# A change to a kernel

A Trainium2 kernel in raw Bass. Each change is traced through the code before it is run; then its result is given, and at the end why.

## The inputs

From the reference program:

~~~python
kernel_name = 'mk_perceiver_d1_seqx_r8_4116b9'
~~~

The reference program's inputs, by name, type and shape:

~~~text
x: float32 [4, 128, 128]
ctx_1024: float32 [4, 2048, 128]
mask_BxS2_bf1: bool [4, 2048]
L0_xattn_ln1_s: float32 [128]
L0_xattn_ln1_b: float32 [128]
L0_xattn_lnc_s: float32 [128]
L0_xattn_lnc_b: float32 [128]
L0_xattn_Wq: float32 [128, 1024]
L0_xattn_Wkv: float32 [128, 2048]
L0_xattn_null_kv: float32 [2, 64]
L0_xattn_Wo: float32 [1024, 128]
L0_xattn_lno_s: float32 [128]
L0_xattn_lno_b: float32 [128]
L0_attn_Wq: float32 [128, 128]
L0_attn_bq: float32 [128]
L0_attn_Wk: float32 [128, 128]
L0_attn_bk: float32 [128]
L0_attn_Wv: float32 [128, 128]
L0_attn_bv: float32 [128]
L0_attn_Wo: float32 [128, 128]
L0_attn_norm_w: float32 [8]
L0_ffn_ln_g: float32 [128]
L0_ffn_ln_b: float32 [128]
L0_ffn_attn_w: float32 [128, 128]
L0_ffn_attn_b: float32 [128]
L0_ffn_gate_w: float32 [128, 8]
L0_ffn_w1: float32 [8, 128, 512]
L0_ffn_b1: float32 [8, 512]
L0_ffn_w2: float32 [8, 512, 128]
L0_ffn_b2: float32 [8, 128]
L0_ffn_next_w: float32 [128, 128]
L0_ffn_next_b: float32 [128]
~~~

## The kernel

This version passes the check below. Parts that the changes do not touch are left out, as marked.

~~~python
from contextlib import ExitStack
import numpy as np
import concourse.bass as bass
from concourse import mybir
ALU = mybir.AluOpType
ACT = mybir.ActivationFunctionType
AX_X = mybir.AxisListType.X
F32 = mybir.dt.float32
F16 = mybir.dt.float16
U8 = mybir.dt.uint8
P = 128
B = 4
NCTX = 2048
JT = NCTX // P
NT = B * JT
H, DH = 16, 64
HT = H * DH // P
GH = 8
NG = B * H // GH
GW = GH * P
# ... lines 21 to 26 stand in the diff
E, FF = 8, 512
FT = FF // P
# ... lines 29 to 34 left out
R_BQKV, R_NEXTB, R_LNOS, R_LNOB, R_NW = 0, 3 * P, 4 * P, 5 * P, 6 * P
NROW = R_NW + D2
M_AW, M_NEXT, M_ATTN = 0, 4, 5
def build(nc, x, ctx_in, mask, Wq, Wkv, Wo, w1, w2, vectors, spread, squares, rope, out):
    with ExitStack() as ctx:
        def sb(name, shape, dt=F32):
            return ctx.enter_context(nc.sbuf_tensor(name, shape, dt))
        sems = {}
        def S(name):
            if name not in sems:
                sems[name] = ctx.enter_context(nc.semaphore(name))
            return sems[name]
        cx = sb("cx", [P, NT, P])
        ch = sb("ch", [P, NT, P], F16)
# ... lines 49 to 58 left out
        wvo = sb("wvo", [P, H, P + 1])
# ... lines 60 to 65 left out
        osum = cx[:, :, :].rearrange("p t d -> p (t d)")
# ... lines 67 to 82 left out
        xb = x_sb
# ... lines 84 to 86 left out
        ident = sb("ident", [P, P])
# ... lines 88 to 90 left out
        awT = sb("awT", [P, 4 * P])
        rowb = sb("rowb", [P, NROW])
        bqkv, nextb = rowb[:, R_BQKV:R_NEXTB], rowb[:, R_NEXTB:R_LNOS]
        lnos, lnob, nw = rowb[:, R_LNOS:R_LNOB], rowb[:, R_LNOB:R_NW], rowb[:, R_NW:NROW]
        late_w = sb("late_w", [P, 2, P])
        nextw, attnw = late_w[:, 0, :], late_w[:, 1, :]
        wm = sb("wm", [P, 3])
        rp = sb("rp", [P, 2 * D2])
        cosw = sb("cosw", [P, D2])
        sinw = sb("sinw", [P, D2])
        eps = sb("eps", [P, 5])
# ... lines 102 to 105 left out
        c0 = sb("c0", [P, P])
        stats = sb("stats", [P, JT, 6])
        stats2 = sb("stats2", [P, B, 6])
        mv = sb("mv", [P, JT, 2])
        mv2 = sb("mv2", [P, B, 2])
        sd = sb("sd", [P, JT])
        sd2 = sb("sd2", [P, B])
        rs = sb("rs", [P, JT])
        rs2 = sb("rs2", [P, B])
        sd3 = sb("sd3", [P, B])
        rs3 = sb("rs3", [P, B])
# ... lines 117 to 123 stand in the diff
        mall = sb("mall", [P, NHEADS], F16)
        pnull = sb("pnull", [P, NHEADS])
        ps = ctx.enter_context(nc.psum_tensor("ps", [P, 8, 512], F32))
        psf = ps[:, :, :].rearrange("p a n -> p (a n)")
        SC = [psf[:, 0:GW], psf[:, GW:2 * GW]]
# ... lines 129 to 165 stand in the diff
        hgh = arena[2][:, 0:1024].bitcast(F16)
        hgl = arena[2][:, 1024:2048].bitcast(F16)
        hb = ql[:, :].bitcast(F32)[:, 0:2048]
        hg = ql[:, :].bitcast(F32)[:, 2048:4096]
        yT = arena[0][:, 0:512]
# ... lines 171 to 176 stand in the diff
            return cols.rearrange("p (j o n) -> p o j n", o=2, n=P)
        UNITS = 2 * AHEAD
        QP = H // 2
# ... lines 180 to 191 left out
        T, V, A, G = nc.tensor, nc.vector, nc.scalar, nc.gpsimd
        @block.sync
        def _(sp):
# ... lines 195 to 217 left out
            sp.dma_start(late_w[:, :, :], squares[M_NEXT:M_ATTN + 1].rearrange("k p n -> p k n")).then_inc(S("late_in"), 16)
            sp.dma_start(rp[:, :], rope).then_inc(S("late_in"), 16)
            for b in range(1, B):
                sp.wait_ge(S("c_split"), b)
                rotate(b)
            sp.wait_ge(S("g_mm"), QP)
            sp.wait_ge(S("wvo_mm"), 2)
            sp.wait_ge(S("c0_mm"), 1)
            for k in range(4):
                if k:
                    sp.wait_ge(S("w_split"), k)
                if k < 2:
                    sp.dma_start(w_stage.rearrange("p (e f) -> p e f", e=4),
                                 w1[4 * k:4 * k + 4].rearrange("e d f -> d e f")).then_inc(S("w_in"), 16)
# ... lines 232 to 237 stand in the diff
            sp.wait_ge(S("stored"), 16)
        @block.gpsimd
        def _(gp):
            n = [0]
            def step(ins):
                n[0] += 1
                ins.then_inc(S("gp_step"), 1)
                gp.wait_ge(S("gp_step"), n[0])
# ... lines 246 to 276 left out
            for b in range(1, B):
# ... lines 278 to 282 left out
                gp.wait_ge(S(f"ctx_in{b}"), 16)
# ... lines 284 to 290 left out
                step(G.tensor_scalar(negmu, gp_sum[:, :, 0], -1.0 / P, 0.0, op0=ALU.mult, op1=ALU.add))
                step(G.tensor_tensor(xt, xt, negmu.unsqueeze(2).to_broadcast([P, JT, P]), ALU.add))
                step(G.tensor_tensor(gp_sq, xt, xt, ALU.mult))
# ... lines 294 to 300 stand in the diff
                step(G.tensor_tensor(clt, xt, cht, ALU.subtract))
                step(G.memset(clt[:, :, 0:1], 0.0))
                G.tensor_copy(cht[:, :, 0:1], mt_b.unsqueeze(2)).then_inc(S("c_split"), 1)
            gp.wait_ge(S("c_split"), B - 1)
            gp.wait_ge(S("g_mm"), QP)
            gp.wait_ge(S("wvo_mm"), 2)
            gp.wait_ge(S("c0_mm"), 1)
            for k in range(4):
                gp.wait_ge(S("w_in"), 16 * (k + 1))
                half = slice(4 * (k % 2), 4 * (k % 2) + 4)
                hi, lo = ((w1h, w1l) if k < 2 else (w2h, w2l))
                hi, lo = (w[:, half].rearrange("p e t n -> p (e t n)") for w in (hi, lo))
# ... lines 313 to 340 stand in the diff
            act.dma_start(wq, Wq).then_inc(S("wq_in"), 16)
            act.dma_start(wkv, Wkv).then_inc(S("wkv_in"), 16)
            act.dma_start(wo, Wo.rearrange("(t p) n -> p t n", p=P)).then_inc(S("wo_in"), 16)
            def root(name, dst, src, e, scale=1.0):
                act.wait_ge(S(name + "_var"), 1)
                A.activation(dst, src, ACT.Sqrt, bias=eps[:, e:e + 1], scale=scale).then_inc(S(name + "_sd"), 1)
            root("x", sd2[:, :], mv2[:, :, 1], 3, 1.0 + 1e-6)
            act.wait_ge(S("wqT_mm"), 1)
            A.activation(wqT, OB.rearrange("p (t n) -> p t n", t=HT), ACT.Copy).then_inc(S("wqT_ready"), 1)
            act.wait_ge(S("xnT_mm"), 1)
            A.activation(xnT, ps[:, 6, :], ACT.Identity, bias=col[:, V_LN1B:V_LN1B + 1],
                         scale=col[:, V_LN1S:V_LN1S + 1]).then_inc(S("xnT_ready"), 1)
            act.wait_ge(S("wkT_mm"), 1)
            A.activation(wkT.rearrange("p t d -> p (t d)"), SC[0], ACT.Copy, scale=QSCALE).then_inc(S("wkT_raw"), 1)
# ... lines 355 to 377 left out
            for what, k in opening:
# ... lines 379 to 384 left out
                elif what == "C":
                    act.wait_ge(S("c0_mm"), 1)
                    A.activation(c0[:, :], ps[:, 0, 0:P], ACT.Copy).then_inc(S("c0_ready"), 1)
                    A.activation(awT[:, :], ps[:, 1, :], ACT.Copy).then_inc(S("c0_ready"), 1)
                elif k % 2 and k >= 3:
                    row_to_slot(k // 2 - 1)
            def exps(s2, pr, with_row=False):
                act.wait_ge(S("qk"), pr * 2 + (s2 + 1))
                if not (isinstance(pr, int) and pr == 0):
                    act.wait_ge(S("pl_ready"), pr * 2 + (s2 - 1))
                A.activation(p32[:, s2, :], SC[s2], ACT.Exp).then_inc(S("p32_ready"), 1)
                if with_row:
                    row_to_slot(pr + (AHEAD - 1))
                if not (isinstance(pr, int) and pr == 0):
                    act.wait_ge(S("av"), pr * 2 + (s2 - 1))
# ... lines 400 to 447 stand in the diff
            for c in range(4):
                act.wait_ge(S("hb_ready"), c + 1)
                for dst in (hgh, hg):
                    A.activation(dst[:, c * 512:(c + 1) * 512], hb[:, c * 512:(c + 1) * 512], ACT.Gelu).then_inc(S("hg_ready"), 1)
            act.wait_ge(S("fo_ready"), 1)
            A.activation(fg, fo, ACT.Gelu).then_inc(S("fg_ready"), 1)
        @block.vector
        def _(dve):
            n = [0]
            def step(ins):
                n[0] += 1
                ins.then_inc(S("dve_step"), 1)
            def settle():
                dve.wait_ge(S("dve_step"), n[0])
# ... lines 462 to 472 stand in the diff
            def one_over(dst, src, name):
# ... lines 474 to 484 stand in the diff
            settle()
# ... lines 486 to 495 left out
            V.tensor_scalar(lmat[:, 1:P], dmat[:, 1:P], V_col(col, V_LNCS), None, op0=ALU.mult).then_inc(S("lmat"), 1)
            dve.wait_ge(S("mask_mm"), 1)
            V.tensor_copy(mcol[:, :], ps[:, 7, 0:NT]).then_inc(S("mask_col"), 1)
# ... lines 499 to 541 left out
                V.tensor_reduce(mx[:, m, half:half + 1], src, op=ALU.max, axis=AX_X, negate=True).then_inc(S("max_read"), 1)
            def head_max(h, m=0):
# ... lines 544 to 546 left out
                V.scalar_tensor_tensor(out=mall[:, bass.ds(h, 1)], in0=mt[:, :], scalar=SHIFT,
                                       in1=nneg[:, bass.ds(h, 1)], op0=ALU.add, op1=ALU.min).then_inc(S("m_ready"), 1)
# ... lines 549 to 554 left out
            V.tensor_tensor(xb[:, :, :], x_sb[:, :, :], lnob.unsqueeze(1).to_broadcast([P, B, P]),
                            ALU.add).then_inc(S("xb_ready"), 1)
            dve.sem_inc(S("sums_ready"), 1)
# ... lines 558 to 685 stand in the diff
            dve.wait_ge(S("z_mm"), 8)
            done(V.tensor_copy(zT, ps[:, 6, :]), "zT_ready")
# ... lines 688 to 728 left out
        def _(pe):
            def mm(o, a, b_, start=True, stop=True, **k):
                return T.matmul(o, a, b_, start=start, stop=stop, **k)
# ... lines 732 to 820 left out
            def qk(s2, pr):
                first = isinstance(pr, int) and pr == 0
# ... lines 823 to 832 left out
            def av(s2, pr, start=False, stop=False):
                pe.wait_ge(S("pl_ready"), pr * 2 + (s2 + 1))
                if start:
                    pe.wait_ge(S("sums_ready"), (pr >> 3) + 1)
# ... lines 837 to 844 left out
            def head_unit(pr, half):
                h = pr + AHEAD
                pe.wait_ge(S("max_read"), h * 2 + half)
# ... lines 848 to 864 stand in the diff
                pair(p1, p1 - 1, start=True)
                with pe.Fori(2, 8) as p:
                    pr = g * 8 + p
                    pair(pr, pr - 1)
                p8 = g * 8 + 8
# ... lines 870 to 914 stand in the diff
                b = hb_ // 2
# ... lines 916 to 937 stand in the diff
                        vcol = b * 512 + (q4 * 4 + j) * 32
# ... lines 939 to 950 stand in the diff
            for b in range(B):
                last = mm(ps[:, 0, b * P:(b + 1) * P], zT[:, b * P:(b + 1) * P], awT[:, 3 * P:4 * P])
# ... lines 953 to 991 left out
def _layout(inputs):
    def get(name):
        return np.ascontiguousarray(inputs[name])
# ... lines 995 to 1023 left out
~~~

## The check

Each version is built for the chip and then run in the instruction-level simulator with its race detector on. The run must end, and the outputs must be finite and agree with the reference within bounds. A version can fail by a data race, a semaphore race, a deadlock, NaN or inf, wrong values, a read of memory that it has not written, or a refusal by the build. The simulator fills memory that was never written with NaN and refuses most reads of bytes that still belong to an earlier tile. The race detector takes semaphore waits and drains, with what follows from them, as order. Queue order serves between TensorE's matmuls and transposes, except in the row-tile case below; on another engine it does not order a compute instruction's write after an earlier compute instruction's read, whatever the distance. It also counts as data races, when nothing orders them, two engines on one PSUM bank and 32-partition quadrant, reads included; two matmuls from different row tiles of one tiling mode into one bank and quadrant; and two Pool instructions in which different Q7 cores both read or both write the same 16 partitions, the cores being counted from each operand's start partition. A wait on an engine's compute instruction covers its earlier compute instructions. Most reads of SBUF or PSUM bytes last written under another tensor's name are refused, padding included.

## Change 1, to the kernel above

~~~diff
--- before.py
+++ after.py
@@ -21,6 +21,7 @@
 NHEADS = B * H
 PAIRS = NG * JT // 2
 AHEAD = 9
+LATE = NHEADS - AHEAD
 SHIFT = 60000.0
 QSCALE = H ** -0.5
 H2, D2 = 16, 8
@@ -117,7 +118,7 @@
         rmask = sb("rmask", [P, JT])
         nmr = sb("nmr", [P, JT])
         gp_col = sb("gp_col", [P, 4, JT])
-        mhalf = sb("mhalf", [P, JT])
+        mhalf = sb("mhalf", [P, DH])
         nneg = sb("nneg", [P, NHEADS])
         mx = sb("mx", [P, 2, 2])
         mt = sb("mt", [P, 1])
@@ -129,37 +130,33 @@
         OB = psf[:, 2 * GW:3 * GW]
         MB = psf[:, 3 * GW:4 * GW]
         arena = [t[:, :, :].rearrange("p t d -> p (t d)").bitcast(F32) for t in (ch, cl, cTh, cTl)]
-        zs = [arena[0][:, 0:2048], arena[0][:, 2048:4096], arena[2][:, 0:2048], arena[2][:, 2048:4096]]
-        zs = [t.rearrange("p (h n) -> p h n", h=H) for t in zs]
-        y_part = arena[3][:, 3456:3584]
-        y3 = arena[1][:, 0:512].rearrange("p (b n) -> p b n", b=B)
-        yh = arena[1][:, 512:1024].rearrange("p (b n) -> p b n", b=B)
-        x1 = arena[1][:, 1024:1536].rearrange("p (b n) -> p b n", b=B)
-        u = arena[1][:, 1536:2048].rearrange("p (b n) -> p b n", b=B)
-        x1u = arena[1][:, 2048:2560].rearrange("p (b n) -> p b n", b=B)
-        uT = arena[1][:, 2560:3072]
-        ident16 = arena[1][:, 3072:3072 + P // 2].bitcast(F16)
-        zT = arena[1][:, 3584:4096]
-        qk = arena[2][:, 0:1024]
-        val = arena[2][:, 1024:1536]
-        qk_sq = arena[2][:, 1536:2560]
-        cross = arena[2][:, 2560:3584]
-        qk3 = qk.rearrange("p (m d) -> p m d", d=D2)
-        cross3 = cross.rearrange("p (m d) -> p m d", d=D2)
+        zs = [a_[:, 0:2048].rearrange("p (h n) -> p h n", h=H) for a_ in (arena[0], arena[2])]
+        y3 = arena[0][:, 2048:2560].rearrange("p (b n) -> p b n", b=B)
+        yh = arena[0][:, 2560:3072].rearrange("p (b n) -> p b n", b=B)
+        x1 = arena[1][:, 0:512].rearrange("p (b n) -> p b n", b=B)
+        u = arena[1][:, 512:1024].rearrange("p (b n) -> p b n", b=B)
+        x1u = arena[1][:, 1024:1536].rearrange("p (b n) -> p b n", b=B)
+        uT = arena[1][:, 1536:2048]
+        ident16 = arena[1][:, 2048:2048 + P // 2].bitcast(F16)
+        zT = arena[1][:, 2112:2624]
+        y_part = arena[1][:, 2624:2752]
+        den = arena[1][:, 2752:2816]
+        rden = arena[1][:, 2816:2880]
+        qk = arena[2][:, 2048:3072]
         vz = arena[3][:, 0:2048]
+        cross = arena[3][:, 2048:2560]
+        qk_sq = arena[3][:, 2560:3072]
+        val = osum[:, 0:512]
+        qk_r = osum[:, 512:1536]
+        rms = osum[:, 1536:1664]
         lateh = ql[:, :].rearrange("p (a n) -> p a n", a=2)
         st = lateh[:, 0, :].rearrange("p (b s h c) -> p b s h c", b=B, s=2, h=H2)
         stT = lateh[:, 1, :].rearrange("p (b s g n) -> p b s g n", b=B, s=2, g=4)
-        qk_r = arena[3][:, 2048:3072]
-        rms = arena[3][:, 3072:3200]
-        rinv = arena[3][:, 3200:3328]
-        den = arena[3][:, 3328:3392]
-        rden = arena[3][:, 3392:3456]
         patt = qh[:, :].bitcast(F32).rearrange("p (s n) -> p s n", s=4)
         w3 = arena[1][:, 0:512].rearrange("p (b n) -> p b n", b=B)
         wh = arena[1][:, 512:1024].rearrange("p (b n) -> p b n", b=B)
-        x2 = arena[1][:, 1536:2048].rearrange("p (b n) -> p b n", b=B)
-        wnT = arena[1][:, 2560:3072]
+        x2 = arena[1][:, 3072:3584].rearrange("p (b n) -> p b n", b=B)
+        wnT = arena[1][:, 3584:4096]
         xaT = arena[0][:, 2048:2560]
         xah = arena[0][:, 2560:2816].bitcast(F16)
         xal = arena[0][:, 2816:3072].bitcast(F16)
@@ -171,6 +168,7 @@
         fo = arena[0][:, 512:1024].rearrange("p (b n) -> p b n", b=B)
         fg = arena[0][:, 1024:1536].rearrange("p (b n) -> p b n", b=B)
         fin = arena[0][:, 1536:2048].rearrange("p (b n) -> p b n", b=B)
+        ST_BANK = [4, 5, 5, 7]
         def by_parity(banks):
             return banks.rearrange("p (o j n) -> p o j n", o=2, n=P)
         def head_order(cols):
@@ -232,6 +230,12 @@
                 else:
                     sp.dma_start(w_stage.rearrange("p (a n) -> p a n", n=P),
                                  w2[4 * k - 8:4 * k - 4].rearrange("e (t p) n -> p (e t) n", p=P)).then_inc(S("w_in"), 16)
+            for n, (h0, h1) in enumerate(((0, 48), (48, 56))):
+                sp.wait_ge(S("sums_ready"), h1 // GH + 1)
+                if n:
+                    sp.wait_ge(S("den_in"), 16 * h0)
+                with sp.Fori(h0, h1) as h:
+                    sp.dma_start(den[:, bass.ds(h, 1)], osum[0:1, bass.ds(h * P, P)]).then_inc(S("den_in"), 16)
             o3 = out.rearrange("b t d -> t b d")
             sp.wait_ge(S("fin"), 1)
             sp.dma_start(o3, fin).then_inc(S("stored"), 16)
@@ -294,7 +298,7 @@
                 step(G.tensor_tensor(gp_sum, gp_sq[:, :, 0:DH], gp_sq[:, :, DH:P], ALU.add))
                 fold(gp_sum)
                 step(G.tensor_scalar(gp_col[:, 1, :], gp_sum[:, :, 0], 1.0 / P, 1e-6, op0=ALU.mult, op1=ALU.add))
-                step(G.tensor_tensor(gp_col[:, 2, :], gp_col[:, 1, :], mhalf[:, :], ALU.pow))
+                step(G.tensor_tensor(gp_col[:, 2, :], gp_col[:, 1, :], mhalf[:, 0:JT], ALU.pow))
                 step(G.tensor_tensor(gp_col[:, 3, :], gp_col[:, 2, :], mt_b, ALU.mult))
                 step(G.tensor_tensor(xt, xt, gp_col[:, 3, :].unsqueeze(2).to_broadcast([P, JT, P]), ALU.mult))
                 step(G.tensor_copy(cht, xt))
@@ -313,28 +317,59 @@
                 step(G.tensor_scalar(w_stage, w_stage, WSCALE, 0.0, op0=ALU.mult, op1=ALU.add))
                 step(G.tensor_copy(hi, w_stage))
                 G.tensor_tensor(lo, w_stage, hi, ALU.subtract).then_inc(S("w_split"), 1)
-            gp.wait_ge(S("sums_ready"), NG + 1)
+            gp.wait_ge(S("sums_ready"), 7)
             G.memset(vz, 0.0).then_inc(S("vz_clear"), 1)
-            gp.wait_ge(S("max_read"), 2 * NHEADS)
             G.memset(lateh[:, 0, :].bitcast(F32), 0.0).then_inc(S("st_clear"), 1)
             G.tensor_copy(ident16, ident[:, :]).then_inc(S("ident16"), 1)
-            for b in range(B // 2):
-                gp.wait_ge(S("zs_dve"), 2 * b + 2)
-                gp.wait_ge(S("zs_act"), 2 * b + 2)
-                for w in (8, 4, 2):
-                    step(G.tensor_tensor(zs[b][:, 0:w], zs[b][:, 0:w], zs[b][:, w:2 * w], ALU.add))
-                G.tensor_tensor(y3[:, b, :], zs[b][:, 0], zs[b][:, 1], ALU.add).then_inc(S("y_gp"), 1)
-            gp.wait_ge(S("rope_ready"), 1)
-            gp.wait_ge(S("qkv_ready"), 1)
-            G.tensor_tensor(cross3[:, :, 0::2], qk3[:, :, 1::2], sinw[:, 0::2].unsqueeze(1).to_broadcast([P, P, 4]),
-                            ALU.mult).then_inc(S("cross"), 1)
-            G.tensor_tensor(cross3[:, :, 1::2], qk3[:, :, 0::2], sinw[:, 1::2].unsqueeze(1).to_broadcast([P, P, 4]),
-                            ALU.mult).then_inc(S("cross"), 1)
-            for hb_ in range(1, 8, 2):
+            def sum_heads(n, b, heads, first):
+                gp.wait_ge(S("zs_read"), n)
+                w = heads // 2
+                while w > 1:
+                    step(G.tensor_tensor(zs[b % 2][:, first:first + w], zs[b % 2][:, first:first + w],
+                                         zs[b % 2][:, first + w:first + 2 * w], ALU.add))
+                    w //= 2
+                step(G.tensor_tensor(y3[:, b, :], zs[b % 2][:, first], zs[b % 2][:, first + 1], ALU.add))
+                G.tensor_tensor(y3[:, b, :], y3[:, b, :], c0[:, :], ALU.add).then_inc(S("y_gp"), 1)
+            def rsqrt(name, s_, dst, src, scale, e, w):
+                gp.wait_ge(S(name + "_var"), s_ + 1)
+                step(G.tensor_scalar(dst, src, scale, e, op0=ALU.mult, op1=ALU.add))
+                G.tensor_tensor(dst, dst, mhalf[:, 0:w], ALU.pow).then_inc(S(name + "_rs"), 1)
+            def norm_rs(name, s_, e):
+                rsqrt(name, s_, rs2[:, 2 * s_:2 * s_ + 2], mv2[:, 2 * s_:2 * s_ + 2, 1], 1.0, e, 2)
+            def cross_part(s_):
+                gp.wait_ge(S("rope_ready"), 1)
+                gp.wait_ge(S("qkv_ready"), s_ + 1)
+                c3 = cross.rearrange("p (m d) -> p m d", d=D2)
+                q3 = qk[:, s_ * 512:(s_ + 1) * 512].rearrange("p (m d) -> p m d", d=D2)
+                for k in range(2):
+                    G.tensor_tensor(c3[:, :, k::2], q3[:, :, 1 - k::2],
+                                    sinw[:, k::2].unsqueeze(1).to_broadcast([P, DH, 4]), ALU.mult).then_inc(S("cross"), 1)
+            def rms_rs(s_):
+                v = rms[:, s_ * DH:(s_ + 1) * DH]
+                rsqrt("rms", s_, v, v, 1.0 / D2, float(np.finfo(np.float32).eps), DH)
+            def causal_cut(hb_):
                 gp.wait_ge(S("squared"), hb_ + 1)
                 pv = patt[:, hb_ % 4, :].rearrange("p (h q) -> p h q", h=GH)
                 G.affine_select(out=pv, in_=pv, compare_op=ALU.is_ge, fill=0.0, base=0,
                                 pattern=[[0, GH], [1, P]], channel_multiplier=-1).then_inc(S("cut_gp"), 1)
+            sum_heads(4, 0, H, 0)
+            sum_heads(8, 1, H, 0)
+            norm_rs("y", 0, 1e-6)
+            norm_rs("x1", 0, 1e-5)
+            sum_heads(12, 2, H, 0)
+            sum_heads(14, 3, GH, 0)
+            cross_part(0)
+            rms_rs(0)
+            norm_rs("y", 1, 1e-6)
+            causal_cut(0)
+            norm_rs("x1", 1, 1e-5)
+            causal_cut(1)
+            causal_cut(2)
+            cross_part(1)
+            rms_rs(1)
+            causal_cut(3)
+            causal_cut(5)
+            causal_cut(7)
         @block.scalar
         def _(act):
             act.dma_start(x_sb[:, :, :], x.rearrange("b t d -> t b d")).then_inc(S("x_in"), 16)
@@ -400,48 +435,61 @@
                 A.activation(ph[:, s2, :], SC[s2], ACT.Exp).then_inc(S("ph_ready"), 1)
             exps(0, 0, True)
             exps(1, 0)
-            with act.Fori(1, NHEADS - AHEAD + 1) as pr:
+            with act.Fori(1, LATE + 1) as pr:
                 exps(0, pr, True)
-                exps(1, pr)
-            with act.Fori(NHEADS - AHEAD + 1, PAIRS) as pr:
-                exps(0, pr)
                 exps(1, pr)
             act.wait_ge(S("null_arg"), 1)
             A.activation(pnull[:, :], pnull[:, :], ACT.Exp).then_inc(S("pnull"), 1)
-            for g in range(NG):
-                act.wait_ge(S("rden"), g + 1)
-                for k in range(GH // 2, GH):
-                    last = A.activation(zs[g // 2][:, g % 2 * GH + k, :],
-                                        ps[:, 4 * (g % 2) + k // 2, k % 2 * (P + 1):k % 2 * (P + 1) + P], ACT.Copy,
-                                        scale=rden[:, g * GH + k:g * GH + k + 1])
-                last.then_inc(S("zs_act"), 1)
-            root("y", sd2[:, :], mv2[:, :, 1], 1)
-            root("x1", sd2[:, :], mv2[:, :, 1], 0)
-            act.wait_ge(S("uT_mm"), 1)
-            A.activation(uT, ps[:, 0, :], ACT.Copy).then_inc(S("uT_ready"), 1)
-            act.wait_ge(S("qkv_ready"), 1)
-            A.activation(qk_sq, qk, ACT.Square).then_inc(S("qk_squared"), 1)
-            root("rms", rinv, rms, 2, 1.0 / D2)
-            act.wait_ge(S("st_hi"), 1)
-            A.activation(st[:, :, 0, :, 2 * D2:3 * D2], st[:, :, 0, :, 0:D2], ACT.Copy).then_inc(S("st_copy"), 1)
-            A.activation(st[:, :, 1, :, D2:2 * D2], st[:, :, 1, :, 0:D2], ACT.Copy).then_inc(S("st_copy"), 1)
-            for b in range(1, B, 2):
+            def tokens_T(s_, bank):
+                act.wait_ge(S("uT_mm"), s_ + 1)
+                A.activation(uT[:, s_ * 2 * P:(s_ + 1) * 2 * P], ps[:, bank, 0:2 * P], ACT.Copy).then_inc(S("uT_ready"), 1)
+            def squares_of(s_):
+                act.wait_ge(S("qkv_ready"), s_ + 1)
+                A.activation(qk_sq, qk[:, s_ * 512:(s_ + 1) * 512], ACT.Square).then_inc(S("qk_squared"), 1)
+            def second_copies(s_):
+                act.wait_ge(S("st_hi"), s_ + 1)
+                b2 = slice(2 * s_, 2 * s_ + 2)
+                A.activation(st[:, b2, 0, :, 2 * D2:3 * D2], st[:, b2, 0, :, 0:D2], ACT.Copy).then_inc(S("st_copy"), 1)
+                A.activation(st[:, b2, 1, :, D2:2 * D2], st[:, b2, 1, :, 0:D2], ACT.Copy).then_inc(S("st_copy"), 1)
+            def parts_T(b):
                 act.wait_ge(S("stT_mm"), b + 1)
-                A.activation(stT[:, b].rearrange("p s g n -> p (s g n)"), ps[:, b, :].bitcast(F16),
+                A.activation(stT[:, b].rearrange("p s g n -> p (s g n)"), ps[:, ST_BANK[b], :].bitcast(F16),
                              ACT.Copy).then_inc(S(f"stT{b}"), 1)
-            act.wait_ge(S("val_ready"), 1)
-            act.wait_ge(S("vz_clear"), 1)
-            vz5 = vz.rearrange("p (b g x) -> p b g x", b=B, g=4)
-            v5 = val.rearrange("p (b n) -> p b n", b=B).rearrange("p b (g j d) -> p b g j d", g=4, d=D2)
-            for k in range(4):
-                A.activation(vz5[:, :, :, k * (32 + D2):k * (32 + D2) + D2], v5[:, :, :, k, :], ACT.Copy).then_inc(S("vz_ready"), 1)
-            act.wait_ge(S("wm_ready"), 1)
-            for hb_ in range(8):
+            def values(s_):
+                act.wait_ge(S("val_ready"), s_ + 1)
+                act.wait_ge(S("vz_clear"), 1)
+                vz5 = vz.rearrange("p (b g x) -> p b g x", b=B, g=4)
+                v5 = val.rearrange("p (b g j d) -> p b g j d", b=B, g=4, d=D2)
+                for k in range(4):
+                    A.activation(vz5[:, 2 * s_:2 * s_ + 2, :, k * (32 + D2):k * (32 + D2) + D2],
+                                 v5[:, 2 * s_:2 * s_ + 2, :, k, :], ACT.Copy).then_inc(S("vz_ready"), 1)
+            def square_pattern(hb_):
                 act.wait_ge(S("s2_mm"), hb_ + 1)
                 if hb_ >= 4:
                     act.wait_ge(S("z_mm"), hb_ - 3)
-                A.activation(patt[:, hb_ % 4, :], psf[:, (hb_ % 3) * GW:(hb_ % 3 + 1) * GW], ACT.Square,
-                             scale=wm[:, 2:3]).then_inc(S("squared"), 1)
+                A.activation(patt[:, hb_ % 4, :], SC[hb_ % 2], ACT.Square, scale=wm[:, 2:3]).then_inc(S("squared"), 1)
+            for pr in range(LATE + 1, PAIRS):
+                exps(0, pr)
+                if pr == PAIRS - 2:
+                    tokens_T(0, 6)
+                exps(1, pr)
+            squares_of(0)
+            second_copies(0)
+            parts_T(0)
+            parts_T(1)
+            act.wait_ge(S("wm_ready"), 1)
+            square_pattern(0)
+            values(0)
+            square_pattern(1)
+            tokens_T(1, 4)
+            square_pattern(2)
+            square_pattern(3)
+            squares_of(1)
+            second_copies(1)
+            parts_T(3)
+            values(1)
+            for hb_ in range(4, 8):
+                square_pattern(hb_)
             act.wait_ge(S("x2_var"), 1)
             A.activation(sd3[:, :], mv2[:, :, 1], ACT.Sqrt, bias=eps[:, 4:5], scale=1.0 + 1e-5).then_inc(S("wh_sd"), 1)
             root("x2", sd2[:, :], mv2[:, :, 1], 0)
@@ -462,11 +510,11 @@
             def done(ins, name, c=1):
                 ins.then_inc(S(name), 1)
                 dve.wait_ge(S(name), c)
-            def moments(src, name):
-                for t in range(B):
+            def moments(src, name, tiles=range(B)):
+                for t in tiles:
                     step(V.bn_stats(stats2[:, t, :], src[:, t, :]))
                 settle()
-                for t in range(B):
+                for t in tiles:
                     step(V.bn_aggr(mv2[:, t, :], stats2[:, t, :]))
                 settle()
                 dve.sem_inc(S(name + "_var"), 1)
@@ -474,11 +522,11 @@
                 dve.wait_ge(S(name + "_sd"), 1)
                 step(V.reciprocal(dst[:, :], src[:, :]))
                 settle()
-            def normalise(dst, src, r, ready):
-                for t in range(B):
+            def normalise(dst, src, r, ready, tiles=range(B)):
+                for t in tiles:
                     V.tensor_scalar(dst[:, t, :], src[:, t, :], mv2[:, t, 0:1], r[:, t:t + 1],
                                     op0=ALU.subtract, op1=ALU.mult).then_inc(S(ready), 1)
-                dve.wait_ge(S(ready), B)
+                dve.wait_ge(S(ready), tiles[-1] + 1)
             for i, e in enumerate((1e-5, 1e-6, float(np.finfo(np.float32).eps), 1e-11, 1e-10)):
                 step(V.memset(eps[:, i:i + 1], e))
             step(V.memset(qbias[:, :], 0.0))
@@ -558,128 +606,163 @@
             def lo_part(s2, pr):
                 dve.wait_ge(S("ph_ready"), pr * 2 + (s2 + 1))
                 V.tensor_tensor(pl[:, s2, :], p32[:, s2, :], ph[:, s2, :], ALU.subtract).then_inc(S("pl_ready"), 1)
-            def pair(pr, with_max=True, sums_of=None):
+            def scale_heads(n):
+                dve.wait_ge(S("zh_mm"), n + 1)
+                if n == 8:
+                    dve.wait_ge(S("y_gp"), 1)
+                if n == 12:
+                    dve.wait_ge(S("y_gp"), 2)
+                V.tensor_tensor(zs[n // 4 % 2][:, n % 4 * 4:n % 4 * 4 + 4], ps[:, 6 + n % 2, :].rearrange("p (h n) -> p h n", h=4),
+                                rden[:, 4 * n:4 * n + 4].unsqueeze(2).to_broadcast([P, 4, P]), ALU.mult).then_inc(S("zs_read"), 1)
+            def one_over_den(h0, h1, count):
+                if count:
+                    dve.wait_ge(S("den_in"), 16 * h1)
+                step(V.tensor_tensor(den[:, h0:h1], den[:, h0:h1], pnull[:, h0:h1], ALU.add))
+                settle()
+                step(V.reciprocal(rden[:, h0:h1], den[:, h0:h1]))
+                settle()
+            def two(s_):
+                return range(2 * s_, 2 * s_ + 2)
+            def out_norm(s_):
+                dve.wait_ge(S("y_gp"), 2 * s_ + 2)
+                moments(y3, "y", two(s_))
+                for t in two(s_):
+                    step(V.scalar_tensor_tensor(out=yh[:, t, :], in0=y3[:, t, :], scalar=mv2[:, t, 0:1], in1=lnos,
+                                                op0=ALU.subtract, op1=ALU.mult))
+            def residual(s_):
+                dve.wait_ge(S("y_rs"), s_ + 1)
+                settle()
+                for t in two(s_):
+                    step(V.scalar_tensor_tensor(out=x1[:, t, :], in0=yh[:, t, :], scalar=rs2[:, t:t + 1], in1=xb[:, t, :],
+                                                op0=ALU.mult, op1=ALU.add))
+                settle()
+                moments(x1, "x1", two(s_))
+            def next_norm(s_):
+                dve.wait_ge(S("x1_rs"), s_ + 1)
+                normalise(u, x1, rs2, "u_ready", two(s_))
+            def keep_sum(s_):
+                b2 = slice(2 * s_, 2 * s_ + 2)
+                step(V.tensor_tensor(x1u[:, b2], x1[:, b2], u[:, b2], ALU.add))
+            def rope_tables():
+                dve.wait_ge(S("late_in"), 2 * 16)
+                step(V.tensor_reduce(wm[:, 0:1], nw, op=ALU.max, axis=AX_X, apply_absolute_value=True))
+                settle()
+                step(V.tensor_scalar(wm[:, 0:1], wm[:, 0:1], 1e-18, None, op0=ALU.max))
+                settle()
+                step(V.reciprocal(wm[:, 1:2], wm[:, 0:1]))
+                done(V.tensor_scalar(wm[:, 2:3], wm[:, 0:1], wm[:, 0:1], 1.0 / D2, op0=ALU.mult, op1=ALU.mult), "wm_ready")
+                settle()
+                step(V.tensor_scalar(cosw[:, :], nw, wm[:, 1:2], None, op0=ALU.mult))
+                settle()
+                step(V.tensor_tensor(sinw[:, 0::2], rp[:, 8:16:2], cosw[:, 1::2], ALU.mult))
+                step(V.tensor_tensor(sinw[:, 1::2], rp[:, 9:16:2], cosw[:, 0::2], ALU.mult))
+                settle()
+                done(V.tensor_tensor(cosw[:, :], rp[:, 0:8], cosw[:, :], ALU.mult), "rope_ready")
+            def rotated(s_):
+                return qk_r[:, s_ * 512:(s_ + 1) * 512].rearrange("p (m d) -> p m d", d=D2)
+            def rope_cos(s_):
+                q = qk[:, s_ * 512:(s_ + 1) * 512]
+                dve.wait_ge(S("qkv_mm"), s_ + 1)
+                done(V.tensor_tensor(q.rearrange("p (b n) -> p b n", b=2), ps[:, 7, :].rearrange("p (b n) -> p b n", b=2),
+                                     bqkv[:, 0:2 * P].unsqueeze(1).to_broadcast([P, 2, 2 * P]), ALU.add), "qkv_ready", s_ + 1)
+                step(V.tensor_tensor(rotated(s_), q.rearrange("p (m d) -> p m d", d=D2),
+                                     cosw[:, :].unsqueeze(1).to_broadcast([P, DH, D2]), ALU.mult))
+            def rope_squares(s_):
+                dve.wait_ge(S("val_mm"), s_ + 1)
+                V.tensor_tensor(val[:, s_ * 2 * P:(s_ + 1) * 2 * P].rearrange("p (b n) -> p b n", b=2),
+                                ps[:, [6, 4][s_], 2 * P:4 * P].rearrange("p (b n) -> p b n", b=2),
+                                bqkv[:, 2 * P:3 * P].unsqueeze(1).to_broadcast([P, 2, P]), ALU.add).then_inc(S("val_ready"), 1)
+                dve.wait_ge(S("qk_squared"), s_ + 1)
+                V.tensor_reduce(rms[:, s_ * DH:(s_ + 1) * DH], qk_sq.rearrange("p (m d) -> p m d", d=D2), op=ALU.add,
+                                axis=AX_X).then_inc(S("rms_var"), 1)
+            def rope_parts(s_):
+                rr = rotated(s_)
+                dve.wait_ge(S("cross"), 2 * s_ + 2)
+                settle()
+                step(V.tensor_tensor(rr, rr, cross.rearrange("p (m d) -> p m d", d=D2), ALU.add))
+                dve.wait_ge(S("rms_rs"), s_ + 1)
+                settle()
+                step(V.tensor_tensor(rr, rr, rms[:, s_ * DH:(s_ + 1) * DH].unsqueeze(2).to_broadcast([P, DH, D2]), ALU.mult))
+                settle()
+                dve.wait_ge(S("st_clear"), 1)
+                b2 = slice(2 * s_, 2 * s_ + 2)
+                r5 = qk_r.rearrange("p (b s h d) -> p b s h d", b=B, s=2, h=H2)[:, b2]
+                s5 = st[:, b2]
+                done(V.tensor_copy(st.rearrange("p b s h c -> p (b s h) c")[:, s_ * DH:(s_ + 1) * DH, 0:D2], rr), "st_hi", s_ + 1)
+                V.tensor_tensor(s5[:, :, 0, :, D2:2 * D2], r5[:, :, 0], s5[:, :, 0, :, 0:D2], ALU.subtract).then_inc(S("st_lo"), 1)
+                V.tensor_tensor(s5[:, :, 1, :, 2 * D2:3 * D2], r5[:, :, 1], s5[:, :, 1, :, 0:D2], ALU.subtract).then_inc(S("st_lo"), 1)
+            def pair(pr, with_max=True, sums_of=None, scaled=None, mid=(), end=()):
                 h = pr + AHEAD
                 if with_max:
                     unit_max(h, 0, MB)
+                if scaled is not None:
+                    scale_heads(2 * scaled)
                 lo_part(0, pr)
+                for f, s_ in mid:
+                    f(s_)
                 if sums_of is not None:
                     dve.wait_ge(S("av"), sums_of * JT + JT)
                     V.tensor_copy(osum[:, bass.ds(sums_of * GW, GW)], OB).then_inc(S("sums_ready"), 1)
                 if with_max:
                     unit_max(h, 1, MB)
                     head_max(h)
+                if scaled is not None:
+                    scale_heads(2 * scaled + 1)
                 lo_part(1, pr)
+                for f, s_ in end:
+                    f(s_)
             pair(0)
             with dve.Fori(0, NG - 2) as g:
                 with dve.Fori(1, 8) as p:
                     pair(g * 8 + p)
                 pair(g * 8 + 8, sums_of=g)
-            g = NG - 2
-            for p in range(1, 8):
-                pair(g * 8 + p, with_max=p < 8 - 1)
-            pair(g * 8 + 8, with_max=False, sums_of=g)
-            with dve.Fori(8 * (NG - 1) + 1, PAIRS) as pr:
-                pair(pr, with_max=False)
+            for pr in range(8 * (NG - 2) + 1, LATE):
+                pair(pr)
             dve.wait_ge(S("m_ready"), NHEADS)
             done(V.tensor_tensor(pnull[:, :], mall[:, :], nneg[:, :], ALU.subtract), "null_arg")
+            dve.wait_ge(S("pnull"), 1)
+            one_over_den(0, 48, 1)
+            mids = {LATE + 5: [(out_norm, 0)], LATE + 6: [(next_norm, 0)], LATE + 8: [(rope_cos, 0)]}
+            ends = {LATE + 5: [(residual, 0)], LATE + 6: [(keep_sum, 0)]}
+            for pr in range(LATE, PAIRS):
+                pair(pr, with_max=False, sums_of=NG - 2 if pr == 8 * (NG - 1) else None,
+                     scaled=pr - LATE if pr < LATE + 7 else None, mid=mids.get(pr, ()), end=ends.get(pr, ()))
+                if pr == LATE + 2:
+                    rope_tables()
+                if pr == LATE + 3:
+                    one_over_den(48, 56, 2)
+            rope_squares(0)
             dve.wait_ge(S("av"), NG * JT)
             V.tensor_copy(osum[:, (NG - 1) * GW:NG * GW], OB).then_inc(S("sums_ready"), 1)
-            dve.wait_ge(S("pnull"), 1)
-            def spread_sum(b):
-                step(V.tensor_tensor(y3[:, b, :], y3[:, b, :], c0[:, :], ALU.add))
-                settle()
-                step(V.bn_stats(stats2[:, b, :], y3[:, b, :]))
-            for g in range(NG):
-                b = g // 2
-                dve.wait_ge(S("zh_mm"), g + 1)
-                set_ = ps[:, 4 * (g % 2):4 * (g % 2) + 4, 0:2 * (P + 1)].rearrange("p a (c n) -> p a c n", c=2)
-                dv = den[:, g * GH:(g + 1) * GH]
-                rv = rden[:, g * GH:(g + 1) * GH]
-                step(V.tensor_tensor(dv.rearrange("p (a c) -> p a c", c=2), set_[:, :, :, P],
-                                     pnull[:, g * GH:(g + 1) * GH].rearrange("p (a c) -> p a c", c=2), ALU.add))
-                settle()
-                step(V.reciprocal(rv, dv))
-                settle()
-                dve.sem_inc(S("rden"), 1)
-                zv = zs[b][:, g % 2 * GH:g % 2 * GH + GH // 2, :].rearrange("p (a c) n -> p a c n", c=2)
-                for c in range(2):
-                    rb = rv.rearrange("p (a c) -> p a c", c=2)[:, 0:2, c:c + 1].to_broadcast([P, 2, P])
-                    step(V.tensor_tensor(zv[:, :, c, :], set_[:, 0:2, c, 0:P], rb, ALU.mult))
-                settle()
-                dve.sem_inc(S("zs_dve"), 1)
-                if b >= B // 2:
-                    dve.wait_ge(S("zs_act"), g + 1)
-                    zg = zs[b][:, g % 2 * GH:(g % 2 + 1) * GH, :].rearrange("p h n -> p n h")
-                    if g % 2 == 0:
-                        step(V.tensor_reduce(y3[:, b, :], zg, op=ALU.add, axis=AX_X))
-                    else:
-                        step(V.tensor_reduce(y_part, zg, op=ALU.add, axis=AX_X))
-                        settle()
-                        step(V.tensor_tensor(y3[:, b, :], y3[:, b, :], y_part, ALU.add))
-                        settle()
-                        spread_sum(b)
-                if g in (5, 6):
-                    dve.wait_ge(S("y_gp"), g - 4)
-                    spread_sum(g - 5)
-            settle()
-            for t in range(B):
-                step(V.bn_aggr(mv2[:, t, :], stats2[:, t, :]))
-            settle()
-            dve.sem_inc(S("y_var"), 1)
-            for t in range(B):
-                step(V.scalar_tensor_tensor(out=yh[:, t, :], in0=y3[:, t, :], scalar=mv2[:, t, 0:1], in1=lnos,
-                                            op0=ALU.subtract, op1=ALU.mult))
-            one_over(rs2, sd2, "y")
-            for t in range(B):
-                step(V.scalar_tensor_tensor(out=x1[:, t, :], in0=yh[:, t, :], scalar=rs2[:, t:t + 1], in1=xb[:, t, :],
-                                            op0=ALU.mult, op1=ALU.add))
-            settle()
-            moments(x1, "x1")
-            one_over(rs2, sd2, "x1")
-            normalise(u, x1, rs2, "u_ready")
-            step(V.tensor_tensor(x1u, x1, u, ALU.add))
-            dve.wait_ge(S("late_in"), 2 * 16)
-            step(V.tensor_reduce(wm[:, 0:1], nw, op=ALU.max, axis=AX_X, apply_absolute_value=True))
-            settle()
-            step(V.tensor_scalar(wm[:, 0:1], wm[:, 0:1], 1e-18, None, op0=ALU.max))
-            settle()
-            step(V.reciprocal(wm[:, 1:2], wm[:, 0:1]))
-            done(V.tensor_scalar(wm[:, 2:3], wm[:, 0:1], wm[:, 0:1], 1.0 / D2, op0=ALU.mult, op1=ALU.mult), "wm_ready")
-            settle()
-            step(V.tensor_scalar(cosw[:, :], nw, wm[:, 1:2], None, op0=ALU.mult))
-            settle()
-            step(V.tensor_tensor(sinw[:, 0::2], rp[:, 8:16:2], cosw[:, 1::2], ALU.mult))
-            step(V.tensor_tensor(sinw[:, 1::2], rp[:, 9:16:2], cosw[:, 0::2], ALU.mult))
-            settle()
-            done(V.tensor_tensor(cosw[:, :], rp[:, 0:8], cosw[:, :], ALU.mult), "rope_ready")
-            dve.wait_ge(S("qkv_mm"), 1)
-            done(V.tensor_tensor(qk.rearrange("p (b n) -> p b n", b=B), ps[:, 1:5, 0:2 * P],
-                                 bqkv[:, 0:2 * P].unsqueeze(1).to_broadcast([P, B, 2 * P]), ALU.add), "qkv_ready")
-            rr = qk_r.rearrange("p (m d) -> p m d", d=D2)
-            step(V.tensor_tensor(rr, qk3, cosw[:, :].unsqueeze(1).to_broadcast([P, P, D2]), ALU.mult))
-            dve.wait_ge(S("qk_squared"), 1)
-            done(V.tensor_reduce(rms, qk_sq.rearrange("p (m d) -> p m d", d=D2), op=ALU.add, axis=AX_X), "rms_var")
-            dve.wait_ge(S("rms_sd"), 1)
-            step(V.reciprocal(rms, rinv))
-            dve.wait_ge(S("cross"), 2)
-            step(V.tensor_tensor(rr, rr, cross3, ALU.add))
-            settle()
-            step(V.tensor_tensor(rr, rr, rms.unsqueeze(2).to_broadcast([P, P, D2]), ALU.mult))
-            settle()
-            dve.wait_ge(S("st_clear"), 1)
-            r5 = qk_r.rearrange("p (b s h d) -> p b s h d", b=B, s=2, h=H2)
-            done(V.tensor_copy(st.rearrange("p b s h c -> p (b s h) c")[:, :, 0:D2], rr), "st_hi")
-            V.tensor_tensor(st[:, :, 0, :, D2:2 * D2], r5[:, :, 0], st[:, :, 0, :, 0:D2], ALU.subtract).then_inc(S("st_lo"), 1)
-            V.tensor_tensor(st[:, :, 1, :, 2 * D2:3 * D2], r5[:, :, 1], st[:, :, 1, :, 0:D2], ALU.subtract).then_inc(S("st_lo"), 1)
-            dve.wait_ge(S("val_mm"), 1)
-            V.tensor_tensor(val.rearrange("p (b n) -> p b n", b=B), ps[:, 5, :].rearrange("p (b n) -> p b n", b=B),
-                            bqkv[:, 2 * P:3 * P].unsqueeze(1).to_broadcast([P, B, P]), ALU.add).then_inc(S("val_ready"), 1)
-            for b in range(0, B, 2):
-                dve.wait_ge(S("stT_mm"), b + 1)
-                V.tensor_copy(stT[:, b].rearrange("p s g n -> p (s g n)"), ps[:, b, :].bitcast(F16)).then_inc(S(f"stT{b}"), 1)
+            rope_parts(0)
+            dve.wait_ge(S("zh_mm"), 15)
+            set_ = ps[:, 0:4, 0:2 * (P + 1)].rearrange("p a (c n) -> p a c n", c=2)
+            last8 = slice(NHEADS - GH, NHEADS)
+            step(V.tensor_copy(den[:, last8].rearrange("p (a c) -> p a c", c=2), set_[:, :, :, P]))
+            settle()
+            one_over_den(NHEADS - GH, NHEADS, 0)
+            zv = zs[1][:, GH:2 * GH].rearrange("p (a c) n -> p a c n", c=2)
+            for c in range(2):
+                rb = rden[:, last8].rearrange("p (a c) -> p a c", c=2)[:, :, c:c + 1].to_broadcast([P, 4, P])
+                step(V.tensor_tensor(zv[:, :, c, :], set_[:, :, c, 0:P], rb, ALU.mult))
+            settle()
+            dve.sem_inc(S("zs_last"), 1)
+            step(V.tensor_reduce(y_part, zs[1][:, GH:2 * GH].rearrange("p h n -> p n h"), op=ALU.add, axis=AX_X))
+            settle()
+            dve.wait_ge(S("y_gp"), B)
+            step(V.tensor_tensor(y3[:, B - 1, :], y3[:, B - 1, :], y_part, ALU.add))
+            settle()
+            out_norm(1)
+            residual(1)
+            next_norm(1)
+            keep_sum(1)
+            rope_cos(1)
+            rope_squares(1)
+            rope_parts(1)
+            dve.wait_ge(S("stT_mm"), 3)
+            V.tensor_copy(stT[:, 2].rearrange("p s g n -> p (s g n)"), ps[:, ST_BANK[2], :].bitcast(F16)).then_inc(S("stT2"), 1)
             dve.wait_ge(S("causal"), 1)
-            for hb_ in range(0, 8, 2):
+            for hb_ in (4, 6):
                 dve.wait_ge(S("squared"), hb_ + 1)
                 pv = patt[:, hb_ % 4, :].rearrange("p (h q) -> p h q", h=GH)
                 V.tensor_tensor(pv, pv, causal[:, :].unsqueeze(1).to_broadcast([P, GH, P]), ALU.mult).then_inc(S("cut_dve"), 1)
@@ -848,17 +931,51 @@
                 if half == 0:
                     pe.wait_ge(S("cT_ready"), (h >> 4) * 32 + 16)
                 max_unit(h, half, MB)
-            def pair(pr, prev, with_max=True, start=False, stop=False):
+            def late_work(n):
+                if n < 14:
+                    if n >= 2:
+                        pe.wait_ge(S("zs_read"), n - 1)
+                    else:
+                        pe.wait_ge(S("max_read"), 2 * NHEADS)
+                    if n == 12:
+                        pe.wait_ge(S("sums_ready"), NG)
+                    for k in range(4 * n, 4 * n + 4):
+                        last = mm(ps[:, 6 + n % 2, k % 4 * P:(k % 4 + 1) * P], osum[:, k * P:(k + 1) * P], wvo[:, k % H, 0:P])
+                    last.then_inc(S("zh_mm"), 1)
+                elif n == 14:
+                    pe.wait_ge(S("zs_read"), 13)
+                    tokens_T(0, 6)
+                elif n == 15:
+                    pe.wait_ge(S("zs_read"), 14)
+                    project(0, 6)
+            def tokens_T(s_, bank):
+                for b in range(2):
+                    pe.wait_ge(S("u_ready"), 2 * s_ + b + 1)
+                    last = T.transpose(ps[:, bank, b * P:(b + 1) * P], u[:, 2 * s_ + b, :], ident[:, :])
+                last.then_inc(S("uT_mm"), 1)
+            def project(s_, bank):
+                pe.wait_ge(S("uT_ready"), s_ + 1)
+                for b in range(2):
+                    last = mm(ps[:, 7, b * 2 * P:(b + 1) * 2 * P], uT[:, (2 * s_ + b) * P:(2 * s_ + b + 1) * P], awT[:, 0:2 * P])
+                last.then_inc(S("qkv_mm"), 1)
+                for b in range(2):
+                    last = mm(ps[:, bank, (2 + b) * P:(3 + b) * P], uT[:, (2 * s_ + b) * P:(2 * s_ + b + 1) * P], awT[:, 2 * P:3 * P])
+                last.then_inc(S("val_mm"), 1)
+            def pair(pr, prev, with_max=True, start=False, stop=False, late=None):
                 qk(0, pr)
                 if prev is not None:
                     av(0, prev, start=start)
                 if with_max:
                     head_unit(pr, 0)
+                if late is not None:
+                    late_work(2 * late)
                 qk(1, pr)
                 if prev is not None:
                     av(1, prev, stop=stop)
                 if with_max:
                     head_unit(pr, 1)
+                if late is not None:
+                    late_work(2 * late + 1)
             pair(0, None)
             with pe.Fori(0, NG - 2) as g:
                 p1 = g * 8 + 1
@@ -870,45 +987,23 @@
                 pe.wait_ge(S("row_ready"), p8 * 16 + 128)
                 pe.wait_ge(S("cT_ready"), (p8 >> 4) * 32 + 32)
                 pair(p8, p8 - 1, stop=True)
-            g = NG - 2
-            for p in range(1, 8):
-                pr = g * 8 + p
-                pair(pr, pr - 1, with_max=p < 7, start=p == 1)
-            pe.wait_ge(S("row_ready"), NHEADS * 16)
-            pair(8 * (NG - 1), 8 * (NG - 1) - 1, with_max=False, stop=True)
-            pair(8 * (NG - 1) + 1, 8 * (NG - 1), with_max=False, start=True)
-            with pe.Fori(8 * (NG - 1) + 2, PAIRS) as pr:
-                pair(pr, pr - 1, with_max=False)
+            for pr in range(8 * (NG - 2) + 1, PAIRS):
+                if pr == 8 * (NG - 1):
+                    pe.wait_ge(S("row_ready"), NHEADS * 16)
+                pair(pr, pr - 1, with_max=pr < LATE, start=pr % 8 == 1, stop=pr % 8 == 0,
+                     late=pr - LATE if pr >= LATE else None)
             av(0, PAIRS - 1)
             av(1, PAIRS - 1, stop=True)
             pe.wait_ge(S("sums_ready"), NG + 1)
-            for g in range(NG):
-                if g >= 2:
-                    pe.wait_ge(S("zs_dve"), g - 1)
-                    pe.wait_ge(S("zs_act"), g - 1)
-                for k in range(GH):
-                    last = mm(ps[:, 4 * (g % 2) + k // 2, k % 2 * (P + 1):(k % 2 + 1) * (P + 1)],
-                              osum[:, g * GW + k * P:g * GW + (k + 1) * P], wvo[:, g % 2 * GH + k, :])
-                last.then_inc(S("zh_mm"), 1)
-            for b in range(B):
-                pe.wait_ge(S("u_ready"), b + 1)
-                last = T.transpose(ps[:, 0, b * P:(b + 1) * P], u[:, b, :], ident[:, :])
-            last.then_inc(S("uT_mm"), 1)
-            pe.wait_ge(S("uT_ready"), 1)
-            for b in range(B):
-                last = mm(ps[:, 1 + b, 0:2 * P], uT[:, b * P:(b + 1) * P], awT[:, 0:2 * P])
-            last.then_inc(S("qkv_mm"), 1)
-            for b in range(B):
-                last = mm(ps[:, 5, b * P:(b + 1) * P], uT[:, b * P:(b + 1) * P], awT[:, 2 * P:3 * P])
-            last.then_inc(S("val_mm"), 1)
-            pe.wait_ge(S("st_lo"), 2)
-            pe.wait_ge(S("st_copy"), 2)
-            pe.wait_ge(S("ident16"), 1)
-            for b in range(B):
+            for k in range(GH):
+                last = mm(ps[:, k // 2, k % 2 * (P + 1):(k % 2 + 1) * (P + 1)],
+                          osum[:, (NHEADS - GH + k) * P:(NHEADS - GH + k + 1) * P], wvo[:, GH + k, :])
+            last.then_inc(S("zh_mm"), 1)
+            def parts_T(b):
                 for s_ in range(2):
                     for q4 in range(4):
                         at = (s_ * 4 + q4) * P
-                        last = T.transpose(ps[:, b, :].bitcast(F16)[:, at:at + P],
+                        last = T.transpose(ps[:, ST_BANK[b], :].bitcast(F16)[:, at:at + P],
                                            st[:, b, s_, 4 * q4:4 * q4 + 4, :].rearrange("p h c -> p (h c)"), ident16)
                 last.then_inc(S("stT_mm"), 1)
             def scores2(hb_):
@@ -916,22 +1011,24 @@
                 if hb_ % 2 == 0:
                     pe.wait_ge(S(f"stT{b}"), 1)
                 if hb_ == 0:
-                    pe.wait_ge(S("stT1"), 1)
-                if hb_ == 1:
-                    pe.wait_ge(S("stT2"), 1)
-                    pe.wait_ge(S("stT3"), 1)
-                if hb_ >= 3:
-                    pe.wait_ge(S("squared"), hb_ - 2)
+                    pe.wait_ge(S("zs_last"), 1)
+                if hb_ >= 2:
+                    pe.wait_ge(S("squared"), hb_ - 1)
                 for q4 in range(4):
                     for jl in range(2):
                         j = hb_ % 2 * 2 + jl
                         r = slice(32 * j, 32 * j + 32)
-                        last = mm(ps[:, hb_ % 3 * 2 + jl, q4 * P:(q4 + 1) * P], stT[r, b, 1, q4, :], stT[r, b, 0, q4, :],
+                        last = mm(ps[:, hb_ % 2 * 2 + jl, q4 * P:(q4 + 1) * P], stT[r, b, 1, q4, :], stT[r, b, 0, q4, :],
                                   tile_position=(32 * j, 0))
                 last.then_inc(S("s2_mm"), 1)
             def weighted(hb_):
                 b, half = hb_ // 2, hb_ % 2
-                pe.wait_ge(S("cut_gp" if half else "cut_dve"), b + 1)
+                if hb_ in (4, 6):
+                    pe.wait_ge(S("cut_dve"), hb_ // 2 - 1)
+                else:
+                    pe.wait_ge(S("cut_gp"), {0: 1, 1: 2, 2: 3, 3: 4, 5: 5, 7: 6}[hb_])
+                if half == 0:
+                    pe.wait_ge(S("vz_ready"), 4 * (b // 2 + 1))
                 for jl in range(2):
                     for q4 in range(4):
                         j = 2 * half + jl
@@ -939,12 +1036,30 @@
                         last = mm(ps[32 * q4:32 * q4 + 32, 6, b * P:(b + 1) * P], vz[:, vcol:vcol + 32],
                                   patt[:, hb_ % 4, (jl * 4 + q4) * P:(jl * 4 + q4 + 1) * P], start=j == 0, stop=j == 3)
                 last.then_inc(S("z_mm"), 1)
-            for hb_ in range(8):
+            pe.wait_ge(S("st_lo"), 2)
+            pe.wait_ge(S("st_copy"), 2)
+            pe.wait_ge(S("ident16"), 1)
+            parts_T(0)
+            parts_T(1)
+            scores2(0)
+            scores2(1)
+            scores2(2)
+            weighted(0)
+            tokens_T(1, 4)
+            scores2(3)
+            weighted(1)
+            project(1, 4)
+            weighted(2)
+            weighted(3)
+            pe.wait_ge(S("st_lo"), 4)
+            pe.wait_ge(S("st_copy"), 4)
+            parts_T(2)
+            parts_T(3)
+            scores2(4)
+            scores2(5)
+            for hb_ in (6, 7):
                 scores2(hb_)
-                if hb_ == 2:
-                    pe.wait_ge(S("vz_ready"), 4)
-                if hb_ >= 2:
-                    weighted(hb_ - 2)
+                weighted(hb_ - 2)
             weighted(6)
             weighted(7)
             pe.wait_ge(S("zT_ready"), 1)
~~~

### Trace

1. Hunks in order.
- Constants: `LATE` = 64 - 9 = 55; `mhalf` grows from 16 to 64 columns.
- Views: two `zs`, `y3`/`yh` in `arena[0]`, `x1`..`rden` in `arena[1]`, `qk` in `arena[2]`, `vz`/`cross`/`qk_sq` in `arena[3]`, `val`/`qk_r`/`rms` in `osum`; `ST_BANK` = [4,5,5,7].
- SP: 56 DMAs move row 0 of `osum` into `den`, on `den_in`.
- Pool: clears move earlier (wait 7 instead of `NG + 1`, and the `max_read` wait goes); head sums, pow-based rsqrt, cross, causal cuts.
- ACT: the late pairs become static, with interleaved work split over `s_` = 0, 1.
- DVE: `scale_heads`, half-batch norms and rope, last eight heads apart.
- PE: `late_work` in banks 6 and 7; tail reordered; scores in banks 0-3.

2. Do the early views hit live context? Each arena has 4096 fp32 columns, 1024 per batch. Pairs 48..63 are groups 6 and 7, batch 3, columns 3072:4096. Everything written during those pairs ends at or below 3072: `yh` 3072, `rden` 2880, `qk` 3072, `qk_sq` 3072. `x2` and `wnT` use 3072:4096 of `arena[1]`, but only after the pairs. No overlap.

3. Pool's clears now wait for `sums_ready` 7. The initial increment plus groups 0..5 gives 7, and the DVE copy waits on `av` 96, so batches 0..2 are consumed. `vz` is batches 0,1. `lateh[:, 0]` is the first half of `ql`. By head order that would be heads 0..31; the layout of `ql` is in omitted lines. `ident16` at 2048:2112 is batch 2, free.

4. `den` DMAs. The first loop needs `sums_ready` 48/8+1 = 7, the second 8 after `den_in` 768. DVE waits 16*48 = 768 and later 896. Could an in-flight DMA of the second batch fill the first count? SP holds it with `sp.wait_ge(S("den_in"), 16 * h0)`, so 768 means all 48 are complete. Source [1,128], destination [128,1]: 128 elements each, partition taken from dim 0. Whether the builder wants equal shapes is not shown.

5. Entry into the late phase. DVE finishes pair 54 (`h` = 63), posts `null_arg`, then waits `pnull`. ACT runs exps(·,55) before it: it needs `qk` 112, `pl_ready` 110, `av` 110. PE pair 55: `qk(0)`, `av(0,54)`, late 0 (waits `max_read` 128, complete), `qk(1)`, `av(1,54)`. None needs DVE beyond pair 54, so no cycle.

6. Late heads. n=0,1 at pair 55, n=12,13 at pair 61. n=2 waits `zs_read` 1, n=3 waits 2, so bank 6+n%2 is read before it is rewritten. Heads 0..47 are covered by the `av` start wait of 7; n=12 waits `sums_ready` 8, given in pair 56. That copy waits `av` 112, from `av(1,55)`, whose `pl_ready` 112 comes from pair 55. Closed.

7. `zs` reuse: n=8 returns to `zs[0]` under `y_gp` 1, n=12 to `zs[1]` under `y_gp` 2. Pool posts both before `norm_rs("y", 0)`. Pair 60: `out_norm` waits `y_gp` 2, from `zs_read` 8 at pair 58. `residual` waits `y_rs` 1, `next_norm` in pair 61 waits `x1_rs` 1; Pool has nothing blocking between. `sum_heads(14, 3, GH, 0)` reads slots 0..7, while the last heads use 8..15.

8. Pair 62: late 14 waits `zs_read` 13 and `u_ready` 2; ACT copies bank 6 between its exps. Late 15 waits `zs_read` 14 and `uT_ready` 1, then writes bank 7 and bank 6 columns 256:512. DVE `rope_cos(0)` in pair 63 waits `qkv_mm` 1. `val`, `qk_r`, `rms` overwrite heads 0..12 of `osum`; PE read them by `zh_mm` 14, and the DMAs ended by `den_in` 896.

9. The same-engine write-after-read on DVE and Pool. The Trainium skill's Vector page says that the drain is no visibility fence between dependent instructions. `moments` settles between stats and aggregate, and `residual` settles before reading `yh` and before `moments(x1)`. Pool's `rs2` rewrite follows `x1_var`, after DVE's settled reads. Pool's second `cross` follows `qkv_ready` 2; ACT's second `qk_sq` write does too, after DVE's first reduction.

10. Banks 0..3. PE waits `sums_ready` 9 before the last heads; DVE has then waited on the last `ph_ready`. `scores2(0)` waits `zs_last`, issued after `settle()` on the PSUM reads. Banks by trip: hb 0 uses 0,1 with row tiles 0,1; hb 1 uses 2,3 with tiles 2,3; hb 2 reuses 0,1 with `squared` 1. Each bank keeps one row tile, which answers the PSUM page's different-row-tile collision warning.

11. Banks 4..7. Bank 4: `parts_T(0)` is read before `stT0`, then tokens and values of half 1. Bank 5: part 1 is read before `stT1` (waited in `scores2(2)`), then part 2. Bank 7: half 1 of qkv is read before `st_lo` 4, then part 3. Bank 6: half-0 values are read before `sums_ready` 9; afterwards, until DVE copies it to `zT`, only `weighted` writes there, each batch complete before the next batch's start. Within a batch each `q4` writes its own 32-partition quadrant, and a start clears accumulate bits only in the quadrants it writes, so the bits cleared by a start spoil no open group.

12. Tail cycle search. Pool order: y1, cut 0, x1 1, cut 1, cut 2, cross 1, rms 1, cut 3. `weighted(0)` needs cut 0, after `y_var` 2; DVE reaches that from `zh_mm` 15 alone. `tokens_T(1)` needs `u_ready` 4, which needs `x1_rs` 2, after cut 0 (`squared` 1). `scores2(3)` needs `squared` 2, before ACT's token copy. `weighted(1)` needs cut 1. `project(1)` follows and feeds `qkv_ready` 2. `weighted(3)` needs cut 3, after `rms_rs(1)`, which needs `qk_squared` 2, after square 3, whose scores are already issued. No cycle.

13. Counts: `cut_gp` order 0,1,2,3,5,7 matches the table 1..6; `cut_dve` gives 1 and 2 for hb 4 and 6. `vz_ready` is 4 then 8. `scores2(4)` takes `stT2`, `scores2(6)` takes `stT3`. `square_pattern(4)` waits `z_mm` 1. All reachable.

14. Values: eps 1e-6, 1e-5 and fp32 eps match the old `root` columns. Batch 3 gets `c0` once in Pool, then `y_part`. Pow already runs on Pool with `mhalf`; its fill is in omitted lines, so columns 16..63 are not visibly initialised. `c0` reaches Pool through ACT's `ph_ready`, DVE and `zs_read`.

15. Weighing: no fault follows from the printed lines. The riskiest new access is the `den` DMA out of `osum` with the later overwrite by `qk_r`, closed by `dve.wait_ge(S("den_in"), 16 * h1)`. Residual risk lies in the DMA shapes, the `mhalf` fill and the `ql` layout. The forecast is a pass.

Verdict before the run: it passes the check (chance of passing: 72 in 100).

### Result

The version passed the check.

## Why change 1 passed

A near version failed with a data race:

~~~text
RaceCondition: Single-core race (core 0)
READ(ch) without proper synchronization with prior op WRITE(ch) which is Pool instruction #137, but this READ is only synchronized with Pool instructions through #132.
Prior Instruction I-408 :  PL TensorTensor wait:S[gp_step]>=98 out=[dt.float32@ch_set+2176:[[4096, 128], [1, 128]]] in=[dt.float32@ch_set+2176:[[4096, 128], [1, 128]], dt.float32@c0_set:[[128, 128], [1, 128]]] op=AluOpType.add  update:S[y_gp]++1
Current Instruction I-1220 : DVE BNStats out=[dt.float32@stats2_set+6:[[24, 128], [1, 6]]] in=[dt.float32@ch_set+2176:[[4096, 128], [1, 128]]]  update:S[dve_step]++1
~~~

From that version to this one:

~~~diff
--- before.py
+++ after.py
@@ -625,4 +625,5 @@
                 return range(2 * s_, 2 * s_ + 2)
             def out_norm(s_):
+                dve.wait_ge(S("y_gp"), 2 * s_ + 2)
                 moments(y3, "y", two(s_))
                 for t in two(s_):
~~~

It could most easily break where DVE takes batch 1's head sum from Pool. `out_norm(0)` sits in `mids` at `LATE + 5`, pair 60. Before it, DVE's only wait on this semaphore is the one for `n == 8`, `y_gp` 1, in pair 59. The wait for `n == 12`, `y_gp` 2, comes in pair 61, too late. In this version `dve.wait_ge(S("y_gp"), 2 * s_ + 2)` gives `y_gp` 2 before `moments(y3, "y", two(s_))`.

The near version lacks only that line. Its message names Pool's add of `c0` at `ch_set+2176` (2048 + 128, so `y3[:, 1, :]`), which updates `y_gp`, and DVE's BNStats reading the same bytes into `stats2_set+6`, batch 1. The read was ordered only through Pool #132, and the write is #137. `sum_heads(8, 1, H, 0)` issues five instructions: three folds, the final head add and the `c0` add. So #132 is batch 0's increment and #137 is batch 1's.

The rule comes from the message and the check: another engine's write must be ordered before the read, and the waits on `zs_read` only order Pool after DVE. For half 1, `dve.wait_ge(S("y_gp"), B)` already gives 4, so the added line matters for half 0.

On a chip. No chip run of this version is shown, and a pass in the simulator leaves that open.

The trace in hindsight. The forecast was right. Step 7 decided it: `out_norm` at pair 60 waits for `y_gp` 2, fed by `zs_read` 8 from pair 58, and Pool posts both sums before `norm_rs("y", 0)`. Recounted, these hold. 

Step 15 ranked the `den` DMAs as riskiest; the near run shows that the `y_gp` wait also carries weight, while removal of a `den_in` wait was not run. Doubts left open on omitted lines or builder behaviour were the [1, 128] to [128, 1] DMA shapes (step 4), the fill of `mhalf` columns 16 to 63 (step 14) and the `ql` layout (step 3). The pass settles these for build and simulator.

To carry over. When a consumer's work is moved into an earlier loop slot, list which semaphore counts its engine has already waited for at that slot, and check that the highest one covers every batch it reads, not just the first.
